# A change to a kernel

A Trainium2 kernel in Tile for eight cores. Each change is traced through the code before it is run; then its result is given, and at the end why.

## The inputs

From the reference program:

~~~python
kernel_name = 'mk_seq_preln_d1_jaxref_r8_56d71a'
_drawn_inputs = setup_float32
def setup_float32(seed: int=0):
    np.random.seed(seed)
    _w = jnp.asarray
    def _L0_attn_setup():
        import math
        import jax, jax.numpy as jnp
        import numpy as np
        B, T, H = (2, 256, 128)
        NH, WINDOW = (16, 32)
        HD = H // NH
        key = jax.random.key(0)
        ks = jax.random.split(key, 4)
        x = jax.random.normal(ks[0], (B, T, H), dtype=jnp.float32)
        W_qkv = jax.random.normal(ks[1], (H, 3 * H), dtype=jnp.float32) * (1.0 / math.sqrt(H))
        b_qkv = jnp.zeros((3 * H,), dtype=jnp.float32)
        W_out = jax.random.normal(ks[2], (H, H), dtype=jnp.float32) * (1.0 / math.sqrt(H))
        b_out = jnp.zeros((H,), dtype=jnp.float32)
        return {'x': x, 'W_qkv': W_qkv, 'b_qkv': b_qkv, 'W_out': W_out, 'b_out': b_out}
    _L0_attn_in = _L0_attn_setup()
    def _L0_ffn_setup():
        import jax, jax.numpy as jnp
        import numpy as np
        DIM = 128
        HID = 512
        E = 8
        TOPK = 2
        ALPHA = 2.0
        B, T = (1, 256)
        DOWN_SCALE = 0.01
        key = jax.random.key(0)
        ks = jax.random.split(key, 8)
        s = 1.0 / np.sqrt(DIM)
        sh = 1.0 / np.sqrt(HID)
        return {'x': jax.random.normal(ks[0], (B, T, DIM), jnp.float32), 'w_router': jax.random.uniform(ks[1], (DIM, E), jnp.float32, -s, s), 'w_up': jax.random.uniform(ks[2], (E - 1, DIM, HID), jnp.float32, -s, s), 'w_gate': jax.random.uniform(ks[3], (E - 1, DIM, HID), jnp.float32, -s, s), 'w_down': jax.random.normal(ks[4], (E - 1, HID, DIM), jnp.float32) * DOWN_SCALE, 'ws_up': jax.random.uniform(ks[5], (DIM, HID), jnp.float32, -s, s), 'ws_gate': jax.random.uniform(ks[6], (DIM, HID), jnp.float32, -s, s), 'ws_down': jax.random.normal(ks[7], (HID, DIM), jnp.float32) * DOWN_SCALE}
    _L0_ffn_in = _L0_ffn_setup()
    _d = {'L0_attn_x': _L0_attn_in['x'], 'L0_attn_W_qkv': _L0_attn_in['W_qkv'], 'L0_attn_b_qkv': _L0_attn_in['b_qkv'], 'L0_attn_W_out': _L0_attn_in['W_out'], 'L0_attn_b_out': _L0_attn_in['b_out'], 'L0_ffn_w_router': _L0_ffn_in['w_router'], 'L0_ffn_w_up': _L0_ffn_in['w_up'], 'L0_ffn_w_gate': _L0_ffn_in['w_gate'], 'L0_ffn_w_down': _L0_ffn_in['w_down'], 'L0_ffn_ws_up': _L0_ffn_in['ws_up'], 'L0_ffn_ws_gate': _L0_ffn_in['ws_gate'], 'L0_ffn_ws_down': _L0_ffn_in['ws_down']}
    _x0 = _d['L0_attn_x']
    _d['L0_attn_x'] = jax.random.normal(jax.random.fold_in(jax.random.key(0), 1), (8, 512, 128), dtype=_x0.dtype)
    del _x0
    return _d
def setup_float32(seed=0):
    import zlib
    import numpy as np
    out = dict(_drawn_inputs(seed))
    spreads = {'L0_attn_b_qkv': (0.0, 0.1), 'L0_attn_b_out': (0.0, 0.1)}
    factors = {'L0_ffn_w_router': 3.015,
     'L0_ffn_w_up': 2.869,
     'L0_ffn_w_gate': 2.977,
     'L0_ffn_w_down': 2.875}
    for name, (base, spread) in spreads.items():
        noise = np.random.default_rng([zlib.crc32(name.encode()), seed]).standard_normal(out[name].shape)
        drawn = base * np.exp(spread * noise) if base else spread * noise
        out[name] = jnp.asarray(drawn.astype(out[name].dtype))
    for name, factor in factors.items():
        out[name] = (out[name] * factor).astype(out[name].dtype)
    return out
def setup_inputs():
    return {k: jnp.asarray(v).astype(jnp.bfloat16) for k, v in setup_float32(0).items()}
~~~

## The kernel

This version passes the check below.

~~~python
import numpy as np
import ml_dtypes
import concourse.bass as bass
import concourse.tile as tile
from concourse import mybir
F32 = mybir.dt.float32
F16 = mybir.dt.float16
BF16 = mybir.dt.bfloat16
I32 = mybir.dt.int32
ACT = mybir.ActivationFunctionType
OP = mybir.AluOpType
AX = mybir.AxisListType
NEG = -1e30
def input_shard_spec():
    return {"L0_attn_x": (("core_a", "core_b", "hbm"), None, None)}
def _consts():
    p = np.arange(128)
    c = p // 32
    qq = p % 32
    k = np.arange(64)
    ident = np.eye(128)
    mask = np.where((k[None] >= qq[:, None] + 1) & (k[None] <= qq[:, None] + 32), 0.0, NEG)
    mask0 = np.where((k[None] >= 32) & (mask == 0.0), 0.0, NEG)
    irep = (qq[:, None] == np.arange(32)[None]).astype(np.float64)
    hm = ((qq[:, None] // 8) == np.arange(4)[None]).astype(np.float64)
    aneg = np.where((p % 8 == 0)[:, None], -1.0, 0.0) * np.ones((1, 64))
    tri = (p[:, None] >= p[None, :]).astype(np.float64)
    ones = np.ones((128, 128))
    iota = np.ones((128, 1)) * np.arange(256)[None]
    c16a = np.concatenate([ident, hm, aneg], axis=1).astype(np.float16)
    c16 = np.concatenate([tri, ones, iota], axis=1).astype(np.float16)
    cbf = np.concatenate([ident, mask, mask0, irep], axis=1).astype(ml_dtypes.bfloat16)
    return c16a, c16, cbf
def kernel(tc: tile.TileContext, ins: dict, outs: list) -> None:
    nc = tc.nc
    x = ins["L0_attn_x"]
    out = outs[0]
    c16a_np, c16_np, cbf_np = _consts()
    c16a_d = nc.inline_tensor(c16a_np, name="c16a")
    c16_d = nc.inline_tensor(c16_np, name="c16")
    cbf_d = nc.inline_tensor(cbf_np, name="cbf")
    from contextlib import ExitStack
    with ExitStack() as es:
        sb = es.enter_context(tc.tile_pool(name="sb", bufs=1))
        wk = es.enter_context(tc.tile_pool(name="wk", bufs=2))
        ps = es.enter_context(tc.tile_pool(name="ps", bufs=1, space=bass.MemoryType.PSUM))
        es_pro = ExitStack()
        ps_pro = es_pro.enter_context(tc.tile_pool(name="ps_pro", bufs=1, space=bass.MemoryType.PSUM))
        es_ms = ExitStack()
        es_ms.enter_context(tc.manual_schedule())
        ones32 = sb.tile([128, 16], F32, name="ones32")
        nc.vector.memset(ones32[:], 1.0)
        dummy = sb.tile([1, 2], F32, name="dummy")
        nc.scalar.activation(out=dummy[:, 0:1], in_=ones32[0:1, 0:1], func=ACT.Exp)
        xn_t = sb.tile([128, 2, 2, 128], BF16, name="x_nat")
        xr = x[0, :, :].rearrange("(h p j) d -> p h j d", h=2, p=128)
        nc.sync.dma_start(out=xn_t[:, 0, :, :], in_=xr[:, 0, :, :])
        c16a = sb.tile([128, c16a_np.shape[1]], F16, name="c16as")
        nc.scalar.dma_start(out=c16a[:], in_=c16a_d[:, :])
        nc.sync.dma_start(out=xn_t[:, 1, :, :], in_=xr[:, 1, :, :])
        wqkv = sb.tile([128, 384], BF16, name="wqkv")
        nc.sync.dma_start(out=wqkv[:], in_=ins["L0_attn_W_qkv"][:, :])
        cbf = sb.tile([128, cbf_np.shape[1]], BF16, name="cbfs")
        nc.scalar.dma_start(out=cbf[:], in_=cbf_d[:, :])
        bq3 = sb.tile([3, 128], BF16, name="bq3")
        nc.scalar.dma_start(out=bq3[:], in_=ins["L0_attn_b_qkv"][:].rearrange("(c p) -> c p", p=128))
        wout = sb.tile([128, 128], BF16, name="wout")
        nc.sync.dma_start(out=wout[:], in_=ins["L0_attn_W_out"][:, :])
        bo = sb.tile([128, 128], BF16, name="bo")
        nc.sync.dma_start(out=bo[:], in_=ins["L0_attn_b_out"][:].unsqueeze(0).to_broadcast([128, 128]))
        wr = sb.tile([128, 8], BF16, name="wr")
        nc.sync.dma_start(out=wr[:], in_=ins["L0_ffn_w_router"][:, :])
        c16 = sb.tile([128, c16_np.shape[1]], F16, name="c16s")
        nc.sync.dma_start(out=c16[:], in_=c16_d[:, :])
        wu = sb.tile([128, 8, 512], BF16, name="wu")
        wg = sb.tile([128, 8, 512], BF16, name="wg")
        wd = sb.tile([128, 8, 4, 128], BF16, name="wd")
        nc.sync.dma_start(out=wu[:, 7, :], in_=ins["L0_ffn_ws_up"][:, :])
        nc.sync.dma_start(out=wg[:, 7, :], in_=ins["L0_ffn_ws_gate"][:, :])
        for e in range(7):
            nc.sync.dma_start(out=wu[:, e, :], in_=ins["L0_ffn_w_up"][e, :, :])
            nc.sync.dma_start(out=wg[:, e, :], in_=ins["L0_ffn_w_gate"][e, :, :])
        nc.sync.dma_start(out=wd[:, 7, :, :], in_=ins["L0_ffn_ws_down"][:, :].rearrange("(j p) d -> p j d", p=128))
        for e in range(7):
            nc.sync.dma_start(out=wd[:, e, :, :], in_=ins["L0_ffn_w_down"][e, :, :].rearrange("(j p) d -> p j d", p=128))
        id16 = c16a[:, 0:128]
        hm = c16a[:, 128:132]
        aneg = c16a[:, 132:196]
        idbf = cbf[:, 0:128]
        mask = cbf[:, 128:192]
        mask0 = cbf[:, 192:256]
        irep = cbf[:, 256:288]
        tri16 = c16[:, 0:128]
        ones16 = c16[:, 128:256]
        iota16 = c16[:, 256:512]
        SC = 1.0 / np.sqrt(8.0)
        PE = nc.tensor
        mhalf = sb.tile([128, 2], F32, name="mhalf")
        nc.gpsimd.memset(mhalf[:], -0.5)
        zero = sb.tile([128, 256], BF16, name="zero")
        nc.vector.memset(zero[:], 0.0)
        xnT = sb.tile([128, 544], F16, name="xnT")
        nc.vector.memset(xnT[:, 0:32], 0.0)
        qT = sb.tile([128, 512], F16, name="qT")
        kT = sb.tile([128, 544], F16, name="kT")
        nc.vector.memset(kT[:, 0:32], 0.0)
        Qz = sb.tile([128, 4, 512], F16, name="Qz")
        Kz = sb.tile([128, 4, 544], F16, name="Kz")
        nc.vector.memset(Kz[:, :, 0:32], 0.0)
        VW = sb.tile([128, 8, 2, 16, 9], F16, name="VW")
        nc.gpsimd.memset(VW[:], 0.0)
        m16s = []
        for n in range(4):
            mt_ = sb.tile([128, 288], F16, name=f"m16_{n}")
            nc.vector.memset(mt_[:], 0.0)
            m16s.append(mt_)
        x1 = sb.tile([128, 4, 128], F32, name="x1")
        rgs, xn2s, xn2Ts, xss = [], [], [], []
        for hf in range(2):
            xn2s.append(sb.tile([128, 2, 128], F16, name=f"xn2_{hf}"))
            xn2Ts.append(sb.tile([128, 256], F16, name=f"xn2T_{hf}"))
            xss.append(sb.tile([128, 512], BF16, name=f"xs_{hf}"))
            rg = sb.tile([1, 18], I32, name=f"rg_{hf}")
            nc.vector.memset(rg[:, 15:16], -1)
            nc.vector.memset(rg[:, 16:17], 1)
            nc.vector.memset(rg[:, 17:18], 2)
            rgs.append(rg)
        mines = [sb.tile([128, 2, 128], BF16, name=f"mine{k}") for k in range(2)]
        everys = [sb.tile([128, 8, 256], BF16, name=f"every{k}") for k in range(2)]
        hmx = sb.tile([128, 4, 256], F16, name="hmx")
        bcol = sb.tile([128, 3], F32, name="bcol")
        bqs = sb.tile([128, 1], F32, name="bqs")
        xb = sb.tile([128, 4, 128], F32, name="xb")
        iota8 = sb.tile([128, 8], F32, name="iota8")
        T = {}
        def ln_stats(src, hf, nm):
            st = wk.tile([128, 2, 6], F32, name="st" + nm, tag="st" + nm)
            mv = T["mv" + nm, hf] = wk.tile([128, 2, 2], F32, name="mv" + nm, tag="mv" + nm)
            for k in range(2):
                nc.vector.bn_stats(out=st[:, k, :], in_=src[:, k, :])
            for k in range(2):
                nc.vector.bn_aggr(out=mv[:, k, :], in_=st[:, k, :])
            ve = wk.tile([128, 2], F32, name="ve" + nm, tag="ve" + nm)
            nc.vector.tensor_scalar(out=ve[:], in0=mv[:, :, 1], scalar1=1e-5, scalar2=None, op0=OP.add)
            rs = T["rs" + nm, hf] = wk.tile([128, 2], F32, name="rs" + nm, tag="rs" + nm)
            nc.gpsimd.tensor_tensor(out=rs[:], in0=ve[:], in1=mhalf[:], op=OP.pow)
        def ln_norm(src, dst, hf, nm):
            mv, rs = T["mv" + nm, hf], T["rs" + nm, hf]
            for k in range(2):
                nc.vector.tensor_scalar(out=dst[:, k, :], in0=src[:, k, :], scalar1=mv[:, k, 0:1],
                                        scalar2=rs[:, k:k + 1], op0=OP.subtract, op1=OP.mult)
        def warm(ap, n):
            for _ in range(n):
                nc.tensor.matmul(ap, lhsT=zero[:, 0:128], rhs=zero[:], start=True, stop=True)
        def p_bias():
            bps = ps.tile([128, 4], BF16, name="bps", tag="psA")
            nc.tensor.transpose(out=bps[:, 0:3], in_=bq3[:], identity=idbf[0:3, 0:3])
            nc.vector.tensor_copy(out=bcol[:], in_=bps[:, 0:3])
            nc.vector.tensor_scalar(out=bqs[:], in0=bcol[:, 0:1], scalar1=SC, scalar2=None, op0=OP.mult)
        def p_hmx():
            for g in range(4):
                nc.scalar.activation(out=hmx[:, g, :], in_=zero[:], func=ACT.Identity, bias=hm[:, g:g + 1])
        def p_norm(hf):
            xn = T["xn", hf] = wk.tile([128, 2, 128], F16, name="xn", tag="xn")
            ln_norm(xn_t[:, hf, :, :], xn, hf, "a")
        def p_T(hf):
            tp = ps.tile([128, 2, 128], F16, name="tp", tag="psA")
            for j in range(2):
                nc.tensor.transpose(out=tp[:, j, :], in_=T["xn", hf][:, j, :], identity=id16)
            nc.scalar.activation(out=xnT[:, 32 + 256 * hf:288 + 256 * hf].rearrange("d (p j) -> d j p", j=2), in_=tp[:],
                                 func=ACT.Copy)
        def p_qk(hf):
            ks = slice(32 + 256 * hf, 288 + 256 * hf)
            pk = T["pk", hf] = ps_pro.tile([128, 256], F32, name="pk", tag=f"pk{hf}")
            pq = T["pq", hf] = ps_pro.tile([128, 256], F32, name="pq", tag=f"pq{hf}")
            nc.tensor.matmul(pk[:], lhsT=wqkv[:, 128:256], rhs=xnT[:, ks], start=True, stop=True)
            nc.tensor.matmul(pq[:], lhsT=wqkv[:, 0:128], rhs=xnT[:, ks], start=True, stop=True)
        def p_q(hf):
            nc.scalar.activation(out=qT[:, 256 * hf:256 * hf + 256], in_=T["pq", hf][:], func=ACT.Identity,
                                 bias=bqs[:], scale=SC)
        def p_k(hf):
            ks = slice(32 + 256 * hf, 288 + 256 * hf)
            nc.vector.tensor_scalar(out=kT[:, ks], in0=T["pk", hf][:], scalar1=bcol[:, 1:2], scalar2=None, op0=OP.add)
        def p_kz(hf, part=None):
            lo, n = (0, 256) if part is None else (128 * part, 128)
            ks = slice(32 + 256 * hf + lo, 32 + 256 * hf + lo + n)
            nc.vector.tensor_tensor(out=Kz[:, :, ks], in0=kT[:, ks].unsqueeze(1).to_broadcast([128, 4, n]),
                                    in1=hmx[:, :, 0:n], op=OP.mult)
        def p_qz(hf):
            cs = slice(256 * hf, 256 * hf + 256)
            nc.gpsimd.tensor_tensor(out=Qz[:, :, cs], in0=qT[:, cs].unsqueeze(1).to_broadcast([128, 4, 256]), in1=hmx[:],
                                    op=OP.mult)
        def p_v(hf):
            pv = ps.tile([128, 4, 16, 8], F32, name="pv", tag="psA")
            for p4 in range(4):
                base = xnT[:, 64 * (4 * hf + p4):64 * (4 * hf + p4) + 96]
                for par in range(2):
                    nc.tensor.matmul(pv[64 * par:64 * par + 64, p4, :, :].rearrange("p a b -> p (a b)"),
                                     lhsT=base[:, 32 * par:32 * par + 64], rhs=wqkv[:, 256:384], start=True, stop=True)
            T["pv", hf] = pv
        def p_vwd(hf):
            pv = T["pv", hf]
            nc.vector.tensor_copy(out=VW[0:64, 4 * hf:4 * hf + 4, 0, :, 0:8], in_=pv[0:64])
        def p_vwa(hf):
            pv = T["pv", hf]
            nc.scalar.activation(out=VW[64:128, 4 * hf:4 * hf + 4, 1, :, 0:8], in_=pv[64:128], func=ACT.Copy)
        Ss, Ts, Mzs, PTs, Os = {}, {}, {}, {}, {}
        def scores(i, rp):
            u = Ss[i, rp] = ps_att.tile([128, 2, 512], F32, name="U", tag="U")
            for c in range(4):
                b = 4 * i + c
                mk = mask0 if b == 0 else mask
                for rl in range(2):
                    rr = slice(64 * rp + 32 * rl, 64 * rp + 32 * rl + 32)
                    o = u[32 * c:32 * c + 32, rl, 0:256].rearrange("p (g k) -> p g k", g=4)
                    nc.tensor.matmul(o, lhsT=qT[rr, 32 * b:32 * b + 32], rhs=Kz[rr, :, 32 * b:32 * b + 64],
                                     start=True, stop=False, tile_position=(rr.start, 32 * c))
                    nc.tensor.matmul(o, lhsT=irep[rr, :], rhs=mk[rr, :].unsqueeze(1).to_broadcast([32, 4, 64]),
                                     start=False, stop=True, tile_position=(rr.start, 32 * c))
        def rowmax(i, rp):
            m = m16s[2 * (i % 2) + rp]
            nc.vector.tensor_reduce(out=m[:, 0:288].rearrange("p (g x) -> p g x", x=72)[:, :, 0:64].rearrange(
                "p g (r y) -> p r g y", y=32)[:, :, :, 0], in_=Ss[i, rp][:, :, 0:256].rearrange("p r (g k) -> p r g k", g=4),
                axis=AX.X, op=OP.max)
        def maxT(i, rp):
            u = Ss[i, rp]
            hp = slice(64 * rp, 64 * rp + 64)
            for g in range(4):
                nc.tensor.matmul(u[hp, g // 2, 128 * (g % 2):128 * (g % 2) + 128],
                                 lhsT=m16s[2 * (i % 2) + rp][:, 64 * g:64 * g + 64], rhs=id16, start=True, stop=True,
                                 tile_position=(0, 64 * rp))
            mz = Mzs[i, rp] = wk.tile([128, 4, 128], F16, name="Mz", tag=f"Mz{rp}")
            nc.scalar.activation(out=mz[hp, :, :].rearrange("p (b g) q -> p b (g q)", b=2), in_=u[hp, :, 0:256], func=ACT.Copy)
        def scoresT(i, rp):
            u = Ss[i, rp]
            if (i // 2) not in PTs:
                PTs[i // 2] = wk.tile([128, 2, 4, 2, 4, 32], F16, name="PT", tag="PT")
            for prl in range(2):
                for par in range(2):
                    c = 2 * prl + par
                    b = 4 * i + c
                    mk = mask0 if b == 0 else mask
                    for rl in range(2):
                        rr = slice(64 * rp + 32 * rl, 64 * rp + 32 * rl + 32)
                        o = u[64 * par:64 * par + 64, rl, 256 + 128 * prl:384 + 128 * prl].rearrange("p (g q) -> p g q", g=4)
                        tp_ = (rr.start, 64 * par)
                        nc.tensor.matmul(o, lhsT=kT[rr, 32 * b:32 * b + 64], rhs=Qz[rr, :, 32 * b:32 * b + 32],
                                         start=True, stop=False, tile_position=tp_)
                        nc.tensor.matmul(o, lhsT=mk[rr, :], rhs=irep[rr, :].unsqueeze(1).to_broadcast([32, 4, 32]),
                                         start=False, stop=False, tile_position=tp_)
                        nc.tensor.matmul(o, lhsT=aneg[rr, :], rhs=Mzs[i, rp][rr, :, 32 * c:32 * c + 32],
                                         start=False, stop=True, tile_position=tp_)
            nc.scalar.activation(out=PTs[i // 2][:, i % 2, 2 * rp:2 * rp + 2, :, :, :].rearrange("p r a g q -> p r (a g q)"),
                                 in_=u[:, :, 256:512], func=ACT.Exp)
        def pv_(i):
            hf, il = i // 2, i % 2
            if il == 0:
                Os[hf] = ps.tile([128, 2, 16, 9], F32, name="O", tag="psB")
            for a in range(2):
                p4 = 2 * il + a
                for h in range(16):
                    nc.tensor.matmul(Os[hf][32 * p4:32 * p4 + 32, :, h, :],
                                     lhsT=PTs[hf][:, il, h // 4, a, h % 4, :],
                                     rhs=VW[:, 4 * hf + p4, :, h, :], start=True, stop=True, tile_position=(0, 32 * p4))
        def t_norm(hf):
            O = Os[hf]
            rec = wk.tile([128, 2, 16], F32, name="rec", tag="rec")
            nc.vector.reciprocal(out=rec[:], in_=O[:, :, :, 8])
            On = T["On", hf] = wk.tile([128, 2, 16, 8], F16, name="On", tag="On")
            nc.vector.tensor_tensor(out=On[:].rearrange("p a h d -> p (a h) d"),
                                    in0=O[:, :, :, 0:8].rearrange("p a h d -> p (a h) d"),
                                    in1=rec[:].rearrange("p a h -> p (a h)").unsqueeze(2).to_broadcast([128, 32, 8]),
                                    op=OP.mult)
        def t_T(hf):
            ot = ps.tile([128, 2, 128], F16, name="ot", tag="ps" + "AB"[hf])
            for par in range(2):
                nc.tensor.transpose(out=ot[:, par, :], in_=T["On", hf][:, par, :, :].rearrange("p h d -> p (h d)"), identity=id16)
            OT = T["OT", hf] = wk.tile([128, 256], F16, name="OT", tag="OT")
            nc.scalar.activation(out=OT[:].rearrange("f (a b q) -> f b a q", a=4, b=2),
                                 in_=ot[:].rearrange("f b (a q) -> f b a q", a=4), func=ACT.Identity, bias=bcol[:, 2:3])
        def t_out(hf):
            op_ = ps.tile([128, 2, 128], F32, name="op", tag="ps" + "AB"[hf])
            for j in range(2):
                nc.tensor.matmul(op_[:, j, :], lhsT=T["OT", hf][:].rearrange("f (p j) -> f j p", j=2)[:, j, :], rhs=wout[:],
                                 start=True, stop=True)
            T["op", hf] = op_
        def t_x1(hf):
            op_ = T["op", hf]
            nc.vector.tensor_tensor(out=x1[:, 2 * hf:2 * hf + 2, :], in0=op_[:], in1=xb[:, 2 * hf:2 * hf + 2, :], op=OP.add)
            ln_stats(x1[:, 2 * hf:2 * hf + 2, :], hf, "b")
        def t_xn2(hf):
            ln_norm(x1[:, 2 * hf:2 * hf + 2, :], xn2s[hf], hf, "b")
        def t_tp2(hf):
            tp2 = ps.tile([128, 2, 128], F16, name="tp2", tag="ps" + "AB"[hf])
            for j in range(2):
                nc.tensor.transpose(out=tp2[:, j, :], in_=xn2s[hf][:, j, :], identity=id16)
            nc.scalar.activation(out=xn2Ts[hf][:], in_=tp2[:].rearrange("d j p -> d (j p)"), func=ACT.Copy)
            nc.scalar.activation(out=xss[hf][:, 0:256], in_=tp2[:].rearrange("d j p -> d (j p)"), func=ACT.Copy)
        def r_top(hf):
            lg = ps.tile([128, 2, 8], F32, name="lg", tag="ps" + "AB"[hf])
            for j in range(2):
                nc.tensor.matmul(lg[:, j, :], lhsT=xn2Ts[hf][:, 128 * j:128 * j + 128], rhs=wr[:], start=True, stop=True)
            mx = wk.tile([128, 2, 8], F32, name="mx", tag="mx")
            ix = wk.tile([128, 2, 8], mybir.dt.uint32, name="ix", tag="ix")
            for j in range(2):
                nc.vector.max(out=mx[:, j, :], in_=lg[:, j, :])
            for j in range(2):
                nc.vector.max_index(out=ix[:, j, :], in_max=mx[:, j, :], in_values=lg[:, j, :])
            oh = T["oh", hf] = wk.tile([128, 8, 2], F16, name="oh", tag="oh")
            nc.vector.tensor_tensor(out=oh[:].rearrange("p e j -> p j e"), in0=iota8[:].unsqueeze(1).to_broadcast([128, 2, 8]),
                                    in1=ix[:, :, 0:1].to_broadcast([128, 2, 8]), op=OP.is_equal)
            ls = T["ls", hf] = wk.tile([128, 2, 8], F32, name="ls", tag="ls")
            nc.vector.tensor_tensor(out=ls[:], in0=lg[:], in1=mx[:, :, 0:1].to_broadcast([128, 2, 8]), op=OP.subtract)
        def r_slots(hf):
            oh = T["oh", hf]
            TR = ps.tile([128, 2, 16], F32, name="TR", tag="ps" + "AB"[hf])
            ohf = oh[:].rearrange("p e j -> p (e j)")
            nc.tensor.matmul(TR[:, 0, :], lhsT=ones16, rhs=ohf, start=True, stop=True)
            nc.tensor.matmul(TR[:, 1, :], lhsT=tri16, rhs=ohf, start=True, stop=True)
            incl = wk.tile([128, 8, 2], F32, name="incl", tag="incl")
            nc.vector.tensor_tensor_scan(out=incl[:].rearrange("p e j -> p (e j)"), data0=ones32[:], data1=TR[:, 0, :],
                                         initial=0.0, op0=OP.mult, op1=OP.add)
            rg = rgs[hf]
            cnt = wk.tile([1, 8], F32, name="cnt", tag="cnt")
            st = wk.tile([1, 8], F32, name="st_", tag="st_")
            g1 = wk.tile([1, 8], F32, name="g1", tag="g1")
            st2 = wk.tile([1, 8], F32, name="st2", tag="st2")
            posr = wk.tile([128, 8, 2], F32, name="posr", tag="posr")
            posm = wk.tile([128, 8, 2], F32, name="posm", tag="posm")
            pos = T["pos", hf] = wk.tile([128, 2], F32, name="pos", tag="pos")
            perm = wk.tile([128, 2, 256], F16, name="perm", tag="perm")
            nc.vector.tensor_reduce(out=cnt[:], in_=TR[0:1, 0, :].rearrange("p (e j) -> p e j", j=2), axis=AX.X, op=OP.add)
            nc.vector.tensor_tensor(out=posr[:].rearrange("p e j -> p (e j)"), in0=incl[:].rearrange("p e j -> p (e j)"),
                                    in1=TR[:, 1, :], op=OP.subtract)
            nc.vector.tensor_tensor(out=st[:], in0=incl[0:1, :, 1], in1=cnt[:], op=OP.subtract)
            nc.vector.tensor_tensor(out=posm[:], in0=posr[:], in1=oh[:], op=OP.mult)
            nc.vector.tensor_scalar(out=g1[:], in0=cnt[:], scalar1=1.0, scalar2=None, op0=OP.min)
            nc.vector.tensor_scalar(out=rg[:, 0:8], in0=cnt[:], scalar1=1.0, scalar2=None, op0=OP.max)
            nc.vector.tensor_reduce(out=pos[:], in_=posm[:].rearrange("p e j -> p j e"), axis=AX.X, op=OP.add)
            nc.vector.scalar_tensor_tensor(out=st2[:], in0=st[:], scalar=255.0, in1=g1[:], op0=OP.add, op1=OP.mult)
            nc.vector.tensor_scalar(out=perm[:, 0, :], in0=iota16, scalar1=pos[:, 0:1], scalar2=None, op0=OP.is_equal)
            nc.vector.tensor_scalar(out=rg[:, 8:15], in0=st2[:, 0:7], scalar1=1.0, scalar2=None, op0=OP.add)
            nc.vector.tensor_scalar(out=perm[:, 1, :], in0=iota16, scalar1=pos[:, 1:2], scalar2=None, op0=OP.is_equal)
            T["perm", hf] = perm
        def r_xp(hf):
            perm = T["perm", hf]
            xp = ps.tile([128, 256], F32, name="xp", tag="ps" + "AB"[hf])
            for j in range(2):
                nc.tensor.matmul(xp[:], lhsT=xn2s[hf][:, j, :], rhs=perm[:, j, :], start=(j == 0), stop=(j == 1))
            nc.scalar.activation(out=xss[hf][:, 256:512], in_=xp[:], func=ACT.Copy)
        def r_regs(hf):
            rg = rgs[hf]
            _, vals = nc.values_load_multi_w_load_instructions(
                rg[:], engines=[mybir.EngineType.PE], min_val=-1, max_val=512,
                skip_runtime_bounds_check_because="counts and starts of 256 slots, at most 511 by construction")
            vm1, v1, v2 = vals[15], vals[16], vals[17]
            sr = [PE.shape_register(8 * hf + i) for i in range(8)]
            shp = [[(v1, vals[e]), (vals[8 + e], v2), (v1, v1), (v1, v1)] for e in range(7)]
            shp.append([(vm1, vals[7]), (v1, v1), (v1, v1), (v1, v1)])
            PE.move_shape(sr[4:8], shp[4:8])
            PE.move_shape(sr[0:4], shp[0:4])
            T["sr", hf] = sr
        def r_soft(hf):
            th = wk.tile([128, 16], F32, name="th", tag="th")
            nc.scalar.activation(out=th[:], in_=T["ls", hf][:].rearrange("p j e -> p (j e)"), func=ACT.Tanh, scale=0.5)
            den = wk.tile([128, 16], F32, name="den", tag="den")
            nc.scalar.activation(out=den[:], in_=th[:], func=ACT.Copy, scale=-1.0, bias=1.0)
            T["den", hf] = den
        def r_soft2(hf):
            rden = wk.tile([128, 16], F32, name="rden", tag="rden")
            nc.vector.reciprocal(out=rden[:], in_=T["den", hf][:])
            esum = wk.tile([128, 2], F32, name="esum", tag="esum")
            nc.vector.tensor_reduce(out=esum[:], in_=rden[:].rearrange("p (j e) -> p j e", j=2), axis=AX.X, op=OP.add)
            es4 = wk.tile([128, 2], F32, name="es4", tag="es4")
            nc.vector.tensor_scalar(out=es4[:], in0=esum[:], scalar1=-4.0, scalar2=None, op0=OP.add)
            p2 = T["p2", hf] = wk.tile([128, 2], F32, name="p2", tag="p2")
            nc.vector.reciprocal(out=p2[:], in_=es4[:])
        def r_soft3(hf):
            p2 = T["p2", hf]
            permp = wk.tile([128, 2, 256], BF16, name="permp", tag="permp")
            for j in range(2):
                nc.vector.tensor_scalar(out=permp[:, j, :], in0=iota16, scalar1=T["pos", hf][:, j:j + 1], scalar2=p2[:, j:j + 1],
                                        op0=OP.is_equal, op1=OP.mult)
            T["permp", hf] = permp
        def r_soft4(hf):
            permp = T["permp", hf]
            ptp = ps.tile([128, 2, 256], BF16, name="ptp", tag="ps" + "AB"[hf])
            for j in range(2):
                for sblk in range(2):
                    nc.tensor.transpose(out=ptp[:, sblk, 128 * j:128 * j + 128],
                                        in_=permp[:, j, 128 * sblk:128 * sblk + 128], identity=idbf)
            permT = T["permT", hf] = wk.tile([128, 2, 256], BF16, name="permT", tag="permT")
            nc.scalar.activation(out=permT[:], in_=ptp[:], func=ACT.Copy)
        def rev(ap):
            return ap[:, ::-1]
        def f_chunk(hf, c):
            sr, xs = T["sr", hf], xss[hf]
            if c == 0:
                T["h", hf] = wk.tile([128, 4, 512], BF16, name="h", tag="h")
            h = T["h", hf]
            G = ps_f.tile([128, 512], F32, name="G", tag="G")
            U = ps_f.tile([128, 512], F32, name="Up", tag="Up")
            for m in range(2):
                W = wg if m == 0 else wu
                bank = (G, U)[m][:]
                nc.tensor.matmul(rev(bank[:, 256:512]).shape_from_register(sr[7]), lhsT=W[:, 7, 128 * c:128 * c + 128],
                                 rhs=rev(zero[:]).shape_from_register(sr[7]), start=True, stop=True)
                for e in range(7):
                    nc.tensor.matmul(bank.shape_from_register(sr[e]), lhsT=W[:, e, 128 * c:128 * c + 128],
                                     rhs=xs[:].shape_from_register(sr[e]), start=True, stop=True)
                nc.tensor.matmul(bank[:, 0:256], lhsT=W[:, 7, 128 * c:128 * c + 128], rhs=xs[:, 0:256], start=True, stop=True)
            sg = wk.tile([128, 512], BF16, name="sg", tag="sg")
            nc.scalar.activation(out=sg[:], in_=G[:], func=ACT.Silu)
            T["gu", hf, c] = (sg, U)
        def f_h(hf, c):
            h = T["h", hf]
            sg, U = T["gu", hf, c]
            nc.vector.tensor_tensor(out=h[:, c, :], in0=sg[:], in1=U[:], op=OP.mult)
        def f_down(hf, c):
            sr, h = T["sr", hf], T["h", hf]
            if c == 0:
                yT = T["yT", hf] = ps_f.tile([128, 512], F32, name="yT", tag="yT", bufs=1)
                T["po", hf] = ps_f.tile([128, 2, 128], F32, name="po", tag="po", bufs=1)
                nc.tensor.matmul(rev(yT[:, 256:512]).shape_from_register(sr[7]), lhsT=wd[:, 7, 0, :],
                                 rhs=rev(zero[:]).shape_from_register(sr[7]), start=True, stop=False, skip_group_check=True)
            yT, po = T["yT", hf], T["po", hf]
            for e in range(7):
                nc.tensor.matmul(yT[:].shape_from_register(sr[e]), lhsT=wd[:, e, c, :],
                                 rhs=h[:, c, :].shape_from_register(sr[e]), start=False, stop=(c == 3), skip_group_check=True)
            for j in range(2):
                nc.tensor.matmul(po[:, j, :], lhsT=h[:, c, 128 * j:128 * j + 128], rhs=wd[:, 7, c, :],
                                 start=(c == 0 and j == 0), stop=False, skip_group_check=True)
        def f_out(hf):
            yT, po = T["yT", hf], T["po", hf]
            ysT = wk.tile([128, 256], BF16, name="ysT", tag="ysT")
            nc.scalar.activation(out=ysT[:], in_=yT[:, 256:512], func=ACT.Copy)
            yp = ps.tile([128, 2, 128], BF16, name="yp", tag="ps" + "AB"[hf])
            for sblk in range(2):
                nc.tensor.transpose(out=yp[:, sblk, :], in_=ysT[:, 128 * sblk:128 * sblk + 128], identity=idbf)
            ys = wk.tile([128, 2, 128], BF16, name="ys", tag="ys")
            nc.vector.tensor_copy(out=ys[:], in_=yp[:])
            for j in range(2):
                for sblk in range(2):
                    nc.tensor.matmul(po[:, j, :], lhsT=T["permT", hf][:, sblk, 128 * j:128 * j + 128], rhs=ys[:, sblk, :],
                                     start=False, stop=(sblk == 1), skip_group_check=True)
            nc.vector.tensor_tensor(out=mines[hf][:], in0=po[:], in1=x1[:, 2 * hf:2 * hf + 2, :], op=OP.add)
        wrm = ps.tile([128, 512], F32, name="wrm", tag="psB")
        def w_(k):
            warm(wrm[:, 0:256], k)
        def send(hf):
            ev, mn = everys[hf], mines[hf]
            with tc.collective(replica_groups=[list(range(8))], shared_outs=[ev[:]], sems=1) as cc:
                (recv,) = cc.sems
                cc.remote_dma_broadcast_einops(ev[:], mn[:].rearrange("p k d -> p (k d)"), remote_sem=recv, repeat="R p f -> S p R f")
                cc.wait_inc(recv, 16, acquire=[ev[:]])
        def store(hf):
            for k in range(2):
                eng = (nc.sync, nc.scalar)[k]
                eng.dma_start(out=out[4 * k:4 * k + 4, 256 * hf:256 * hf + 256, :].rearrange("r (p j) d -> p r (j d)", p=128),
                              in_=everys[hf][:, 4 * k:4 * k + 4, :])
        w_(18)
        p_hmx()
        ln_stats(xn_t[:, 0, :, :], 0, "a")
        ln_stats(xn_t[:, 1, :, :], 1, "a")
        nc.gpsimd.memset(VW[0:64, :, 0, :, 8:9], 1.0)
        nc.gpsimd.memset(VW[64:128, :, 1, :, 8:9], 1.0)
        p_norm(0); p_T(0)
        p_bias(); p_norm(1)
        w_(3)
        p_qk(0); p_q(0); p_k(0); p_T(1); p_kz(0, 0); p_qz(0)
        p_v(0)
        p_qk(1); p_q(1)
        w_(4)
        es_pro.close()
        es_att = ExitStack()
        ps_att = es_att.enter_context(tc.tile_pool(name="ps_att", bufs=3, space=bass.MemoryType.PSUM))
        U = [(i, rp) for i in range(4) for rp in range(2)]
        def unit_top(n):
            scores(*U[n]); rowmax(*U[n])
        scores(*U[0]); p_k(1); rowmax(*U[0])
        scores(*U[1]); p_kz(0, 1); rowmax(*U[1])
        p_qz(1)
        w_(6)
        maxT(*U[0])
        maxT(*U[1]); w_(2); unit_top(2); w_(2); scoresT(*U[0])
        p_kz(1); p_vwa(0)
        nc.gpsimd.tensor_tensor(out=xb[:], in0=xn_t[:].rearrange("p h j d -> p (h j) d"),
                                in1=bo[:].unsqueeze(1).to_broadcast([128, 4, 128]), op=OP.add)
        w_(2); maxT(*U[2]); w_(2); unit_top(3); w_(2); scoresT(*U[1])
        p_vwd(0)
        w_(2); maxT(*U[3]); unit_top(4); scoresT(*U[2]); pv_(0); p_v(1)
        nc.vector.tensor_copy(out=iota8[:], in_=iota16[:, 0:8])
        p_vwd(1)
        maxT(*U[4]); p_vwa(1); unit_top(5); scoresT(*U[3])
        maxT(*U[5]); unit_top(6); scoresT(*U[4]); pv_(1)
        t_norm(0)
        maxT(*U[6]); unit_top(7); scoresT(*U[5]); t_T(0)
        maxT(*U[7]); scoresT(*U[6]); t_out(0); t_x1(0); pv_(2)
        scoresT(*U[7])
        nc.scalar.activation(out=dummy[:, 1:2], in_=ones32[0:1, 0:1], func=ACT.Silu)
        t_xn2(0); t_tp2(0)
        pv_(3); t_norm(1); t_T(1); r_top(0); t_out(1); r_slots(0); t_x1(1); r_xp(0); r_regs(0)
        r_soft(0)
        es_att.close()
        ps_f = es.enter_context(tc.tile_pool(name="ps_f", bufs=2, space=bass.MemoryType.PSUM))
        t_xn2(1)
        f_chunk(0, 0); t_tp2(1); f_h(0, 0); f_chunk(0, 1)
        r_top(1); f_h(0, 1); f_down(0, 0); r_slots(1); f_chunk(0, 2); r_xp(1)
        r_regs(1)
        f_h(0, 2); r_soft2(0); r_soft3(0); f_down(0, 1); f_chunk(0, 3); f_h(0, 3); r_soft4(0); f_down(0, 2)
        f_chunk(1, 0); r_soft(1); f_h(1, 0); f_down(0, 3); f_out(0); send(0); f_chunk(1, 1); f_h(1, 1); f_down(1, 0); r_soft2(1); r_soft3(1)
        f_chunk(1, 2); f_h(1, 2); f_down(1, 1); r_soft4(1); f_chunk(1, 3); f_h(1, 3); f_down(1, 2); f_down(1, 3)
        f_out(1)
        send(1)
        store(0)
        store(1)
        es_ms.close()
~~~

## The check

Each version is built for the chip and then run in the instruction-level simulator with its race detector on. The run must end, and the outputs must be finite and agree with the reference within bounds. A version can fail by a data race, a semaphore race, a deadlock, NaN or inf, wrong values, a read of memory that it has not written, or a refusal by the build. The simulator fills memory that was never written with NaN and refuses most reads of bytes that still belong to an earlier tile. Tile gives a tile its slot at its first write; tiles of one tag take their slots in the order in which the code first writes them, while other ready work may be reordered; a deadlock over slots is found when the kernel is built.

## Change 1, to the kernel above

~~~diff
--- before.py
+++ after.py
@@ -44,6 +44,8 @@
         sb = es.enter_context(tc.tile_pool(name="sb", bufs=1))
         wk = es.enter_context(tc.tile_pool(name="wk", bufs=2))
         ps = es.enter_context(tc.tile_pool(name="ps", bufs=1, space=bass.MemoryType.PSUM))
+        es_s0 = ExitStack()
+        ps_s0 = es_s0.enter_context(tc.tile_pool(name="ps_s0", bufs=1, space=bass.MemoryType.PSUM))
         es_pro = ExitStack()
         ps_pro = es_pro.enter_context(tc.tile_pool(name="ps_pro", bufs=1, space=bass.MemoryType.PSUM))
         es_ms = ExitStack()
@@ -110,8 +112,8 @@
         VW = sb.tile([128, 8, 2, 16, 9], F16, name="VW")
         nc.gpsimd.memset(VW[:], 0.0)
         m16s = []
-        for n in range(4):
-            mt_ = sb.tile([128, 288], F16, name=f"m16_{n}")
+        for n in range(2):
+            mt_ = sb.tile([128, 544], F16, name=f"m16_{n}")
             nc.vector.memset(mt_[:], 0.0)
             m16s.append(mt_)
         x1 = sb.tile([128, 4, 128], F32, name="x1")
@@ -204,54 +206,55 @@
         def p_vwa(hf):
             pv = T["pv", hf]
             nc.scalar.activation(out=VW[64:128, 4 * hf:4 * hf + 4, 1, :, 0:8], in_=pv[64:128], func=ACT.Copy)
-        Ss, Ts, Mzs, PTs, Os = {}, {}, {}, {}, {}
-        def scores(i, rp):
-            u = Ss[i, rp] = ps_att.tile([128, 2, 512], F32, name="U", tag="U")
-            for c in range(4):
-                b = 4 * i + c
-                mk = mask0 if b == 0 else mask
-                for rl in range(2):
-                    rr = slice(64 * rp + 32 * rl, 64 * rp + 32 * rl + 32)
-                    o = u[32 * c:32 * c + 32, rl, 0:256].rearrange("p (g k) -> p g k", g=4)
-                    nc.tensor.matmul(o, lhsT=qT[rr, 32 * b:32 * b + 32], rhs=Kz[rr, :, 32 * b:32 * b + 64],
-                                     start=True, stop=False, tile_position=(rr.start, 32 * c))
-                    nc.tensor.matmul(o, lhsT=irep[rr, :], rhs=mk[rr, :].unsqueeze(1).to_broadcast([32, 4, 64]),
-                                     start=False, stop=True, tile_position=(rr.start, 32 * c))
-        def rowmax(i, rp):
-            m = m16s[2 * (i % 2) + rp]
-            nc.vector.tensor_reduce(out=m[:, 0:288].rearrange("p (g x) -> p g x", x=72)[:, :, 0:64].rearrange(
-                "p g (r y) -> p r g y", y=32)[:, :, :, 0], in_=Ss[i, rp][:, :, 0:256].rearrange("p r (g k) -> p r g k", g=4),
-                axis=AX.X, op=OP.max)
-        def maxT(i, rp):
-            u = Ss[i, rp]
-            hp = slice(64 * rp, 64 * rp + 64)
-            for g in range(4):
-                nc.tensor.matmul(u[hp, g // 2, 128 * (g % 2):128 * (g % 2) + 128],
-                                 lhsT=m16s[2 * (i % 2) + rp][:, 64 * g:64 * g + 64], rhs=id16, start=True, stop=True,
-                                 tile_position=(0, 64 * rp))
-            mz = Mzs[i, rp] = wk.tile([128, 4, 128], F16, name="Mz", tag=f"Mz{rp}")
-            nc.scalar.activation(out=mz[hp, :, :].rearrange("p (b g) q -> p b (g q)", b=2), in_=u[hp, :, 0:256], func=ACT.Copy)
-        def scoresT(i, rp):
-            u = Ss[i, rp]
-            if (i // 2) not in PTs:
-                PTs[i // 2] = wk.tile([128, 2, 4, 2, 4, 32], F16, name="PT", tag="PT")
-            for prl in range(2):
-                for par in range(2):
-                    c = 2 * prl + par
+        Ss, Mzs, PTs, Os = {}, {}, {}, {}
+        def scores(i):
+            u = Ss[i] = (ps_s0 if i % 2 == 0 else ps_att).tile([128, 2, 512], F32, name="S", tag="S")
+            for rp in range(2):
+                for c in range(4):
                     b = 4 * i + c
                     mk = mask0 if b == 0 else mask
                     for rl in range(2):
                         rr = slice(64 * rp + 32 * rl, 64 * rp + 32 * rl + 32)
-                        o = u[64 * par:64 * par + 64, rl, 256 + 128 * prl:384 + 128 * prl].rearrange("p (g q) -> p g q", g=4)
-                        tp_ = (rr.start, 64 * par)
-                        nc.tensor.matmul(o, lhsT=kT[rr, 32 * b:32 * b + 64], rhs=Qz[rr, :, 32 * b:32 * b + 32],
-                                         start=True, stop=False, tile_position=tp_)
-                        nc.tensor.matmul(o, lhsT=mk[rr, :], rhs=irep[rr, :].unsqueeze(1).to_broadcast([32, 4, 32]),
-                                         start=False, stop=False, tile_position=tp_)
-                        nc.tensor.matmul(o, lhsT=aneg[rr, :], rhs=Mzs[i, rp][rr, :, 32 * c:32 * c + 32],
-                                         start=False, stop=True, tile_position=tp_)
-            nc.scalar.activation(out=PTs[i // 2][:, i % 2, 2 * rp:2 * rp + 2, :, :, :].rearrange("p r a g q -> p r (a g q)"),
-                                 in_=u[:, :, 256:512], func=ACT.Exp)
+                        o = u[32 * c:32 * c + 32, rl, 256 * rp:256 * rp + 256].rearrange("p (g k) -> p g k", g=4)
+                        nc.tensor.matmul(o, lhsT=qT[rr, 32 * b:32 * b + 32], rhs=Kz[rr, :, 32 * b:32 * b + 64],
+                                         start=True, stop=False, tile_position=(rr.start, 32 * c))
+                        nc.tensor.matmul(o, lhsT=irep[rr, :], rhs=mk[rr, :].unsqueeze(1).to_broadcast([32, 4, 64]),
+                                         start=False, stop=True, tile_position=(rr.start, 32 * c))
+        def rowmax(i):
+            m = m16s[i % 2]
+            o = m[:].rearrange("p (g x) -> p g x", x=136)[:, :, 0:128].rearrange("p g (s r y) -> p r s g y", s=2, r=2)[:, :, :, :, 0]
+            nc.vector.tensor_reduce(out=o, in_=Ss[i][:].rearrange("p r (s g k) -> p r s g k", s=2, g=4), axis=AX.X, op=OP.max)
+        def maxT(i):
+            u = Ss[i]
+            for g in range(4):
+                nc.tensor.matmul(u[:, 0, 128 * g:128 * g + 128], lhsT=m16s[i % 2][:, 128 * g:128 * g + 128], rhs=id16,
+                                 start=True, stop=True)
+            mz = Mzs[i] = wk.tile([128, 4, 128], F16, name="Mz", tag="Mz")
+            nc.scalar.activation(out=mz[:].rearrange("p g q -> p (g q)"), in_=u[:, 0, :], func=ACT.Copy)
+        def scoresT(i):
+            u = ps_att.tile([128, 2, 512], F32, name="T", tag="T")
+            if (i // 2) not in PTs:
+                PTs[i // 2] = wk.tile([128, 2, 4, 2, 4, 32], F16, name="PT", tag="PT")
+            for rp in range(2):
+                for prl in range(2):
+                    for par in range(2):
+                        c = 2 * prl + par
+                        b = 4 * i + c
+                        mk = mask0 if b == 0 else mask
+                        for rl in range(2):
+                            rr = slice(64 * rp + 32 * rl, 64 * rp + 32 * rl + 32)
+                            cc = 256 * rp + 128 * prl
+                            o = u[64 * par:64 * par + 64, rl, cc:cc + 128].rearrange("p (g q) -> p g q", g=4)
+                            tp_ = (rr.start, 64 * par)
+                            nc.tensor.matmul(o, lhsT=kT[rr, 32 * b:32 * b + 64], rhs=Qz[rr, :, 32 * b:32 * b + 32],
+                                             start=True, stop=False, tile_position=tp_)
+                            nc.tensor.matmul(o, lhsT=mk[rr, :], rhs=irep[rr, :].unsqueeze(1).to_broadcast([32, 4, 32]),
+                                             start=False, stop=False, tile_position=tp_)
+                            nc.tensor.matmul(o, lhsT=aneg[rr, :], rhs=Mzs[i][rr, :, 32 * c:32 * c + 32],
+                                             start=False, stop=True, tile_position=tp_)
+            nc.scalar.activation(
+                out=PTs[i // 2][:, i % 2, :, :, :, :].rearrange("p (s r) a g q -> p r s (a g q)", s=2),
+                in_=u[:].rearrange("p r (s x) -> p r s x", s=2), func=ACT.Exp)
         def pv_(i):
             hf, il = i // 2, i % 2
             if il == 0:
@@ -464,44 +467,39 @@
         ln_stats(xn_t[:, 1, :, :], 1, "a")
         nc.gpsimd.memset(VW[0:64, :, 0, :, 8:9], 1.0)
         nc.gpsimd.memset(VW[64:128, :, 1, :, 8:9], 1.0)
-        p_norm(0); p_T(0)
-        p_bias(); p_norm(1)
+        p_norm(0); p_T(0); p_norm(1)
         w_(3)
-        p_qk(0); p_q(0); p_k(0); p_T(1); p_kz(0, 0); p_qz(0)
+        p_qk(0); p_bias(); p_q(0); p_k(0); p_T(1); p_kz(0, 0); p_qz(0)
         p_v(0)
+        w_(3)
+        scores(0)
         p_qk(1); p_q(1)
+        p_kz(0, 1); p_k(1)
         w_(4)
         es_pro.close()
         es_att = ExitStack()
-        ps_att = es_att.enter_context(tc.tile_pool(name="ps_att", bufs=3, space=bass.MemoryType.PSUM))
-        U = [(i, rp) for i in range(4) for rp in range(2)]
-        def unit_top(n):
-            scores(*U[n]); rowmax(*U[n])
-        scores(*U[0]); p_k(1); rowmax(*U[0])
-        scores(*U[1]); p_kz(0, 1); rowmax(*U[1])
+        ps_att = es_att.enter_context(tc.tile_pool(name="ps_att", bufs=1, space=bass.MemoryType.PSUM))
+        rowmax(0); w_(4); scores(1)
+        p_vwa(0)
+        maxT(0)
         p_qz(1)
-        w_(6)
-        maxT(*U[0])
-        maxT(*U[1]); w_(2); unit_top(2); w_(2); scoresT(*U[0])
-        p_kz(1); p_vwa(0)
+        rowmax(1)
+        w_(3); scoresT(0)
+        p_kz(1); p_vwd(0); p_v(1)
         nc.gpsimd.tensor_tensor(out=xb[:], in0=xn_t[:].rearrange("p h j d -> p (h j) d"),
                                 in1=bo[:].unsqueeze(1).to_broadcast([128, 4, 128]), op=OP.add)
-        w_(2); maxT(*U[2]); w_(2); unit_top(3); w_(2); scoresT(*U[1])
-        p_vwd(0)
-        w_(2); maxT(*U[3]); unit_top(4); scoresT(*U[2]); pv_(0); p_v(1)
+        maxT(1); scores(2); rowmax(2); scoresT(1); pv_(0)
         nc.vector.tensor_copy(out=iota8[:], in_=iota16[:, 0:8])
-        p_vwd(1)
-        maxT(*U[4]); p_vwa(1); unit_top(5); scoresT(*U[3])
-        maxT(*U[5]); unit_top(6); scoresT(*U[4]); pv_(1)
+        p_vwd(1); p_vwa(1)
+        maxT(2); scores(3); rowmax(3); scoresT(2); pv_(1)
         t_norm(0)
-        maxT(*U[6]); unit_top(7); scoresT(*U[5]); t_T(0)
-        maxT(*U[7]); scoresT(*U[6]); t_out(0); t_x1(0); pv_(2)
-        scoresT(*U[7])
+        maxT(3); t_T(0); scoresT(3); t_out(0); t_x1(0); pv_(2)
         nc.scalar.activation(out=dummy[:, 1:2], in_=ones32[0:1, 0:1], func=ACT.Silu)
         t_xn2(0); t_tp2(0)
         pv_(3); t_norm(1); t_T(1); r_top(0); t_out(1); r_slots(0); t_x1(1); r_xp(0); r_regs(0)
         r_soft(0)
         es_att.close()
+        es_s0.close()
         ps_f = es.enter_context(tc.tile_pool(name="ps_f", bufs=2, space=bass.MemoryType.PSUM))
         t_xn2(1)
         f_chunk(0, 0); t_tp2(1); f_h(0, 0); f_chunk(0, 1)
~~~

### Trace

1. The diff, hunk by hunk.
- Pools: a PSUM pool `ps_s0` (bufs=1) opens between `ps` and `ps_pro`.
- `m16s`: two tiles of [128, 544] F16 replace four of [128, 288].
- `scores`, `rowmax`, `maxT`, `scoresT`: one unit per `i`, both `rp` halves in one tile. Tag "S" lives in `ps_s0` (even i) or `ps_att` (odd i), tag "T" in `ps_att`, and there is one "Mz" tag.
- Schedule: `p_bias` moves after `p_qk(0)`, `scores(0)` before `p_qk(1)`, and `p_kz(0, 1)`, `p_k(1)` before `es_pro.close()`. `ps_att` gets bufs=1, the unit sequence is rewritten, and `es_s0.close()` is added.

2. PSUM banks. `ps` has tags psA and psB: 2 banks. `ps_s0` "S" is [128, 2, 512] F32, 4 KiB: 2 banks. `ps_pro` has pk0, pq0, pk1, pq1: 4 banks. The sum is 8. After `es_pro.close()`, `ps_att` holds "S" 2 and "T" 2, again 8. After `es_att.close()` and `es_s0.close()`, `ps_f` takes G 2, Up 2, yT 1, po 1, plus 2: 8. Pools close innermost first. Space fits exactly. For SBUF, m16 goes from 2304 to 2176 bytes per partition.

3. Names. Is `ps_att` read before it exists? `scores(0)` evaluates `(ps_s0 if i % 2 == 0 else ps_att)`; for i=0 the second arm is not evaluated. `scores(1)` runs after the assignment. `Ts`, `U` and `unit_top` have no remaining reader; `f_chunk` binds its own `U`.

4. Moved reads at the start. `p_q(0)` reads `bqs` and `p_k(0)` reads `bcol`; `p_bias()` writes both and stands just before them. psA order is tp(0), bps, tp(1), pv(0); each is read out by ACT or DVE instructions written before the next first write. `p_norm(1)` takes the second "xn" slot and needs nothing from the bias.

5. Does `scores(0)` read `Kz` columns not yet written? Blocks b=0..3 read `Kz[rr, :, 32 * b:32 * b + 64]`, columns 0 to 159. Columns 0:32 come from the memset and `p_kz(0, 0)` writes 32:160. `qT` 0:128 comes from `p_q(0)`. `scores(1)`, b=4..7, reads 128:288, completed by `p_kz(0, 1)`. `scores(2)`, b=8..11, reads 256:416, and `scores(3)` up to 544; `p_kz(1)` precedes both and `p_k(1)` precedes it. For `scoresT`, `Qz` 0:256 comes from `p_qz(0)` and 256:512 from `p_qz(1)`, written before `scoresT(0)`. All covered.

6. `rowmax`. 544 = 4*136. The output position is 136g + 64s + 32r, as [128, r2, s2, g4]. The input is `p r (s g k) -> p r s g k` with k=64, so reducing X leaves r, s, g in the same order. Is the five-entry input pattern legal? The Trainium skill's SBUF page says an operand is a start address with the ISA's 4-D step/count pairs, with partitions in a separate channel count; four free dims fit that reading. The output has three. No refusal follows from the printed rules, though this is a wider read than before.

7. `maxT`. Window g is columns 128g to 128g+127. Entries of group g sit at 128g + 8g + {0,32,64,96}, at most 128g+120 for g=3, so each window holds exactly its own group. Output row 64s+32r+8g holds the max; other rows are zero since `m16s` is memset whole. In `scoresT`, `aneg[rr, :]` is -1 on rows p%8==0, so each 32-row sum yields minus the max of that g. The columns `32 * c:32 * c + 32` are partition 32c+q through `id16`. Values agree. Four F32 groups of 128 fill bank 0 exactly. They overwrite scores that `rowmax` has already read, since maxT needs its `m16s`.

8. `m16s[i % 2]`: `rowmax(2)` rewrites tile 0 after `maxT(0)`; `rowmax(3)` rewrites tile 1 after `maxT(1)`. Tile tracks these WAR edges.

9. `scoresT` layout. Column `256 * rp + 128 * prl` with (g q) inside it gives x = (a g q). The Exp writes `p (s r) a g q -> p r s (a g q)`, index 2*rp+rl = h//4, as `pv_` reads. Both sides are [128, 2, 2, 256]. All 1024 columns are written: 2 rp × 2 prl × 128 in each bank, on both 64-partition halves.

10. Accumulation groups. Each start to stop run is consecutive within one bank and quadrant; the interleaved `rl` goes to the other bank. A later start clears bits, not data, and earlier groups there are already finished. Sums hold.

11. Row tiles. Bank `rl` formerly saw one row tile per unit; now it sees rows 32rl and then 64+32rl. The PSUM page says different row tiles may not write one bank at the same time, and the measured error is for one bank × quadrant. Can they overlap? At the boundary in `scores`, PE order is: row 0 twice (bank 0, c=3), row 32 twice (bank 1), then row 64 (bank 0, c=0). The two row-32 matmuls share a PE tile, so the second follows the first through it. Starts and ends are in program order, so the row-0 pair, issued earlier and equally long, is through before row 64 starts. The quadrants there differ as well (3 against 0); the same quadrant returns only after many more matmuls. In `scoresT` three row-32 matmuls separate them, and the halves differ (64:128 against 0:64). No overlap is shown, but no semaphore guards it and Tile gives queue order only. It stays a risk if the detector demands more than that.

12. Slots and deadlock. S(2) needs S(0), last read by the ACT copy in `maxT(0)`, written earlier. S(3) needs S(1), last read in `maxT(1)`. T(1) needs the Exp of T(0). On psA, pv(1) comes after `p_vwa(0)` and `p_vwd(0)`, and `t_T(0)` after `p_vwd(1); p_vwa(1)`. On psB, the last `w_` precedes `pv_(0)`, and `t_norm(0)` precedes `pv_(2)`. No consumer stands after the next first write, so no cycle appears.

13. PV data. `pv_(0)` needs VW of half 0, written by `p_vwa(0)` and `p_vwd(0)`, and the Exp of `scoresT(0)`. `pv_(2)` follows `scoresT(3)` and both half-1 writes. `ps_att` reuses `ps_pro` banks only after `p_q(1)` and `p_k(1)` read them, through pool release.

14. Weighing. Columns, layouts, banks and slots all close. The riskiest new access is one bank written by two row tiles (step 11), held apart by the outer `for rp` loop with the alternating `rl`; next is the four-free-dim reduce. The forecast is a pass, with a PSUM conflict as the main alternative.

Verdict before the run: it passes the check (chance of passing: 69 in 100).

### Result

The version failed with a data race.

~~~text
concourse.bass_interp.WorkerRaceCondition: Worker process crashed during simulation: 1 (exit code 1), 2 (exit code 1), 3 (exit code 1), 4 (exit code 1), 5 (exit code 1), 6 (exit code 1), 7 (exit code 1), 8 (exit code 1)
Worker 1 raised bass_rust.PsumBankConflict: PSUM bank conflict (core 0): PE WRITE(S_289) and the earlier PE WRITE(S_289) both use PSUM bank 2, partitions 0-31, and nothing orders them: the earlier instruction is PE instruction #82 and engine PE is only synchronized with PE instructions through #56. PSUM collision: two Tensor Engine matmuls from different row tiles (stationary operands at SBUF partitions 0 and 64, tiling mode 32x32) write the same PSUM bank quadrant (partitions 0-31 and 0-31) without ordering. The PE array runs different row tiles of one tiling mode concurrently; on trn2 this i [cut]
Prior Instruction I-291 :  PE Matmult out=[dt.float32@S_289_set:[[1024, 32], [1, 256]]] in=[dt.bfloat16@cbfs_122_set+192:[[288, 32], [0, 4], [1, 64]], dt.bfloat16@cbfs_122_set+256:[[288, 32], [1, 32]]] start_tensor_calc=False stop_tensor_calc=True tile_size=(32, 32) tile_position=(0, 0) ldweights=False  layer=timed_kernel
Current Instruction I-306 :  PE Matmult out=[dt.float32@S_289_set+256:[[1024, 32], [1, 256]]] in=[dt.float16@Kz_171_set+139264:[[2176, 32], [544, 4], [1, 64]], dt.float16@qT_167_set+32768:[[512, 32], [1, 32]]] start_tensor_calc=True stop_tensor_calc=False tile_size=(32, 32) tile_position=(64, 0) ldweights=False  layer=timed_kernel
Prior Instruction Traceback:
File "kernel.py", line 475, in kernel
scores(0)
File "kernel.py", line 221, in scores
nc.tensor.matmul(o, lhsT=irep[rr, :], rhs=mk[rr, :].unsqueeze(1).to_broadcast([32, 4, 64]),
~~~

## Trying a fix

Step 11 found this. I-291 is the mask matmul of `scores(0)` at rp=0, c=0, rl=0; I-306 is `Kz` row 64, rp=1, c=0: both write bank 2, partitions 0-31. PE instruction #82 lies beyond synchronized #56. `scoresT` repeats the slip. Both need a cross-engine reader between `rp` halves.

~~~diff
--- before.py
+++ after.py
@@ -221,8 +221,12 @@
                         nc.tensor.matmul(o, lhsT=irep[rr, :], rhs=mk[rr, :].unsqueeze(1).to_broadcast([32, 4, 64]),
                                          start=False, stop=True, tile_position=(rr.start, 32 * c))
-        def rowmax(i):
+                if rp == 0:
+                    rowmax(i, 0)
+        def rowmax(i, rp=1):
             m = m16s[i % 2]
-            o = m[:].rearrange("p (g x) -> p g x", x=136)[:, :, 0:128].rearrange("p g (s r y) -> p r s g y", s=2, r=2)[:, :, :, :, 0]
-            nc.vector.tensor_reduce(out=o, in_=Ss[i][:].rearrange("p r (s g k) -> p r s g k", s=2, g=4), axis=AX.X, op=OP.max)
+            o = m[:].rearrange("p (g x) -> p g x", x=136)[:, :, 64 * rp:64 * rp + 64].rearrange(
+                "p g (r y) -> p r g y", y=32)[:, :, :, 0]
+            nc.vector.tensor_reduce(out=o, in_=Ss[i][:, :, 256 * rp:256 * rp + 256].rearrange("p r (g k) -> p r g k", g=4),
+                                    axis=AX.X, op=OP.max)
         def maxT(i):
             u = Ss[i]
@@ -253,7 +257,7 @@
                             nc.tensor.matmul(o, lhsT=aneg[rr, :], rhs=Mzs[i][rr, :, 32 * c:32 * c + 32],
                                              start=False, stop=True, tile_position=tp_)
-            nc.scalar.activation(
-                out=PTs[i // 2][:, i % 2, :, :, :, :].rearrange("p (s r) a g q -> p r s (a g q)", s=2),
-                in_=u[:].rearrange("p r (s x) -> p r s x", s=2), func=ACT.Exp)
+                nc.scalar.activation(
+                    out=PTs[i // 2][:, i % 2, 2 * rp:2 * rp + 2, :, :, :].rearrange("p r a g q -> p r (a g q)"),
+                    in_=u[:, :, 256 * rp:256 * rp + 256], func=ACT.Exp)
         def pv_(i):
             hf, il = i // 2, i % 2
~~~

The first reduce or Exp reads both banks after the rp=0 matmuls. Tile serializes two engines on one bank, so the rp=1 matmuls wait for that reader and, through it, for the earlier row tiles. Within a half, each bank has one row tile. Bank totals stay at 8 and every wait points backward in program order. The remaining risk is that same-bank wait despite disjoint columns, or a later fault so far hidden; a pass is likely. Chance of passing: 86 in 100.

The patched version passed the check.

The pass bears out the cause and shows both halves ordered, though neither hunk was tested alone and the patched version was not run on a chip. The patch cures the fault. It gives up the merged reduce and the merged Exp, and PE cannot run the rp=1 matmuls while DVE or ACT reads the rp=0 half. "Both need a cross-engine reader" is too strong: a drain of PE between the halves would also order them.

## Why change 1 failed

The deciding rule is in the message and on the PSUM page: different row tiles of one tiling mode may not write one bank quadrant without synchronization, and queue order does not supply it. Before the change each `(i, rp)` had its own `U`, so within `scores` or `scoresT` a bank saw one row tile.

The rule is the chip's: that page measured error 1004 for such writes at 4 or more columns. Whether this pair, with 14 matmuls issued between the two, would overlap on silicon was not tested.

The trace in hindsight. Step 11 found the exact hazard and then closed it with timing: "the row-0 pair, issued earlier and equally long, is through before row 64 starts". That assumed that in-order completion counts as ordering. The PSUM page puts synchronization of different row tiles on software, and Tile gives two TensorE writes queue order only; step 11 itself noted "no semaphore guards it". That should have been the finding.

It also worked through only the boundary neighbours, which sit in different quadrants, and set the same-quadrant pair aside because it "returns only after many more matmuls". Distance in the queue is no wait.

Step 10's sums hold in the patched version. Step 6's legality holds too: the build accepted the failing version's reduce, which the patched version splits in two. Step 14 ranked the right place but forecast a pass; its claim that the two row tiles are "held apart" by the loop order repeats the error of step 11, since loop order is only queue order.

To carry over. When a change merges PSUM tiles that were separate per row tile, list for each bank and 32-partition quadrant the row positions and tiling modes of all matmuls writing it; two different rows of one tiling mode need a wait or drain between them, however far apart they are issued.
